# A change to a kernel

A Trainium2 kernel in raw Bass. Each change is traced through the code before it is run; then its result is given, and at the end why.

## The inputs

The reference program's inputs, by name, type and shape:

~~~text
x: float32 [3327, 256]
adj: float32 [3327, 3327]
L0_gnn_W: float32 [512, 256]
L0_gnn_a_w: float32 [256]
L0_gnn_a_b: float32 []
L0_gnn_fc_w: float32 [256, 256]
L0_gnn_fc_b: float32 [256]
L0_ffn_router_w: float32 [64, 256]
L0_ffn_w1: float32 [1024, 256]
L0_ffn_b1: float32 [1024]
L0_ffn_w2: float32 [256, 1024]
L0_ffn_b2: float32 [256]
L1_gnn_W_neigh: float32 [256, 256]
L1_gnn_b_neigh: float32 [256]
L1_gnn_W_self: float32 [256, 256]
L1_gnn_b_self: float32 [256]
L1_ffn_Wg: float32 [256, 8]
L1_ffn_bg: float32 [8]
L1_ffn_W1: float32 [8, 256, 1024]
L1_ffn_b1: float32 [8, 1024]
L1_ffn_W2: float32 [8, 512, 256]
L1_ffn_b2: float32 [8, 256]
~~~

## The kernel

This version passes the check below. Parts that the changes do not touch are left out, as marked.

~~~python
import math
from contextlib import ExitStack
import concourse.bass as bass
from concourse import mybir
ALU = mybir.AluOpType
ACT = mybir.ActivationFunctionType
AX_X = mybir.AxisListType.X
F32 = mybir.dt.float32
F16 = mybir.dt.float16
BF16 = mybir.dt.bfloat16
I32 = mybir.dt.int32
ds = bass.ds
P = 128
N = 3327
T = -(-N // P)
NP = T * P
D = 256
KD = D // P
# ... lines 19 to 27 left out
assert T % 2 == 0 and NP - N < P
ROW = D + 2
def wait(eng, sem, value):
    if not (isinstance(value, int) and value <= 0):
        eng.wait_ge(sem, value)
def steps(eng, body, first, last, total, unroll=2):
    assert (last - first) % unroll == 0 and unroll % 2 == 0
    for t in range(first):
        body(t, t % 2)
    with eng.Fori(first, last - unroll + 1, unroll) as i:
        for u in range(unroll):
            body(i + u, (first + u) % 2)
# ... lines 40 to 55 left out
def settled(eng, passed, *waits):
    for sem, count in waits:
        wait(eng, sem, count)
    eng.sem_inc(passed, 1)
class RowNorm:
    def __init__(self, nc, ctx, make, name, stats):
        sb = lambda n: ctx.enter_context(nc.sbuf_tensor(f"{name}_{n}", [P, T], F32))
# ... lines 63 to 69 left out
    def finish(self, dve):
        v = self.nc.vector
        step = Chain(dve, self.chain)
# ... lines 73 to 76 left out
        step.count = 3
# ... lines 78 to 81 left out
        step.count = 6
# ... lines 83 to 86 left out
        step(v.reciprocal(self.rstd[:, :], self.std[:, :]))
# ... lines 88 to 92 left out
        self.eng, self.sem, self.count = eng, sem, 0
# ... lines 94 to 109 left out
def blocks_at(t):
    return [t] if not isinstance(t, int) else BLOCK_AT.get(t, [])
def blocks_done(t, n):
    return t + n if not isinstance(t, int) else sum(len(BLOCK_AT[i]) for i in range(t)) + n
# ... lines 114 to 116 left out
def attention(nc, t, dram):
    with ExitStack() as ctx:
        sb = lambda n, s, d=F32: ctx.enter_context(nc.sbuf_tensor(n, s, d))
        sem = semaphores(nc, ctx)
        X, ident, stats, t_sq, parameters = t["X"], t["ident"], t["stats"], t["e_sq"], t
        G = sb("G", [P, T, 2 * D], F16)
        S2row = sb("S2row", [P, NP])
        S2low = sb("S2low", [P, NP])
        adjf = [sb(f"adjf{u}", [P, NP]) for u in range(2)]
        bias = [sb(f"maskbias{u}", [P, NP], BF16) for u in range(2)]
        score = [sb(f"score{u}", [P, NP]) for u in range(2)]
        probs = [sb(f"probs{u}", [P, NP]) for u in range(2)]
        PT = sb("PT", [P, 4, NP], F16)
# ... lines 130 to 153 left out
        PS = ctx.enter_context(nc.psum_tensor("PS", [P, 8, 512], F32))
# ... lines 155 to 167 left out
        g_done, g_hi, g_lo, s_ready, fcb_added = sem("a_g"), sem("a_ghi"), sem("a_glo"), sem("a_s"), sem("a_fcb")
        s_low, unit_set, f_squared, f_summed, f_rooted, f_chain = (sem("a_slow"), sem("a_unit"), sem("a_fsq"),
                                                                   sem("a_fsum"), sem("a_froot"), sem("a_fchain"))
        zeroed, spare_in, pad_set, mask_waits = sem("b_zeroed"), sem("b_spare"), sem("b_pad"), sem("b_mask_waits")
        adj_in = [sem(f"adj_in{u}") for u in range(2)]
        mask_ready, leaky_ready, masked_ready, shift_ready = sem("b_mask"), sem("b_leaky"), sem("b_masked"), sem("b_shift")
        probs_ready, turned, hi_ready, lo_ready = sem("b_probs"), sem("b_turned"), sem("b_hi"), sem("b_lo")
        pool_hi, pool_lo, exp_waits, add_waits = sem("b_pool_hi"), sem("b_pool_lo"), sem("b_exp_waits"), sem("b_add_waits")
        inverted, acc_ready, scale_ready, weighed = sem("b_inverted"), sem("b_acc"), sem("b_scale"), sem("b_weighed")
        x_ready, stats_done = sem("b_x"), sem("b_stats")
# ... lines 178 to 184 stand in the diff
        @block.sync
        def _(sp):
            sp.dma_start(fcw[:, :, :], dram["fcw"].rearrange("(k p) n -> p k n", p=P)).then_inc(fcw_in, 16)
            for n, (a, b) in enumerate(XG):
                sp.dma_start(xT[:, a:b, :, :], dram["xT"][:, a:b, :, :]).then_inc(xT_in[n], 16)
                sp.dma_start(X[:, a:b, :], dram["x"][:, a:b, :]).then_inc(x_in[n], 16)
            for u in range(2):
                sp.dma_start(adjf[u][:, :], adjv[u, :, :]).then_inc(adj_in[u], 16)
            sp.dma_start(t["b1c"][:, :], dram["b1c"]).then_inc(b1c_in, 16)
            sp.wait_ge(pad_set, 4)
# ... lines 195 to 200 stand in the diff
                        sp.wait_ge(mask_ready, t - 1)
                        sp.dma_start(adjf[u][:, :], adjv[t, :, :]).then_inc(adj_in[u], 16)
                    sp.dma_start(slots[t, :, :, :], blank[:, :].unsqueeze(1).to_broadcast([P, E1, ROW])
                                 ).then_inc(zeroed, 16)
                for n, at in enumerate(blocks_at(t - 3)):
# ... lines 206 to 212 stand in the diff
            for a, b in XG:
                pool.wait_ge(x_stats, b)
                fcb = dram["fcb"].unsqueeze(1).to_broadcast([P, b - a, D])
                pool.dma_start(X[:, a:b, :], fcb, accum_op=ALU.add).then_inc(fcb_added, 16)
            def shift(t, u):
                settled(pool, add_waits, (masked_ready, t + 1))
                nc.gpsimd.tensor_scalar(shift_by[u][:, :], rowmax[u][:, :], -1.0, LOG_P_SCALE,
                                        ALU.mult, ALU.add).then_inc(shift_ready, 1)
            def split(t, u, g):
                a, b = TG[g]
                settled(pool, add_waits, (hi_ready, NG * t + g + 1))
                nc.gpsimd.tensor_copy(PThi[u][:, a * P:b * P], raw[:, :]).then_inc(pool_hi, 1)
                settled(pool, add_waits, (pool_hi, t + 1))
# ... lines 226 to 237 stand in the diff
            act.dma_start(aw, dram["aw"]).then_inc(u_in, 16)
            act.dma_start(W[:, :, :], dram["W"].rearrange("(k p) n -> p k n", p=P)).then_inc(u_in, 16)
            act.dma_start(ident[:, :], dram["ident"]).then_inc(ident_in, 16)
            act.dma_start(ab[:, :], dram["ab"]).then_inc(ab_in, 16)
            def deviation(n):
                a, b = XG[n]
                act.wait_ge(var_done, n + 1)
                nc.scalar.activation(lstd[:, a:b], lvar[:, a:b], ACT.Sqrt).then_inc(std_done, 1)
            def row_back(c):
                a, b = CK[c]
# ... lines 248 to 256 left out
            def hi(t, u, g):
# ... lines 258 to 261 left out
                if g == 2:
                    settled(act, exp_waits, (pool_lo, t))
# ... lines 264 to 271 left out
            def square_block(t, n, at):
                settled(act, exp_waits, (block_in, 16 * blocks_done(t, n) + 16))
                nc.scalar.activation(block_of[:, :], block_of[:, :], ACT.Square,
                                     accum_out=t_sq[:, ds(at, 1)]).then_inc(block_squared, 1)
            def exponent(t, u):
                settled(act, exp_waits, (shift_ready, t + 1), (turned, NG * (t - 1)), (inverted, t - 1))
                nc.scalar.activation(probs[u][:, 0:N], score[u][:, 0:N], ACT.Exp, bias=shift_by[u][:, :],
                                     accum_out=total[u][:, :]).then_inc(probs_ready, 1)
            def iteration(t, u):
                first = isinstance(t, int) and t == 0
                if live(t):
                    hi(t, u, 0)
                if first:
                    hi(t, u, 1)
                    hi(t, u, 2)
                if live(t + 1):
                    exponent(t + 1, 1 - u)
                if live(t) and not first:
                    hi(t, u, 1)
                    hi(t, u, 2)
# ... lines 292 to 304 stand in the diff
                if isinstance(t, int) and t == T:
                    act.wait_ge(b1c_in, 16)
                    act.wait_ge(block_squared, BLOCKS)
                    nc.scalar.activation(block_of[:, 0:MF], parameters["b1c"][:, :], ACT.Square,
                                         accum_out=t_sq[:, B1_AT:B1_AT + 1]).then_inc(block_squared, 1)
            act.wait_ge(fcw_in, 16)
            nc.scalar.activation(probs[0][:, 0:KD * D], fcw[:, :, :].rearrange("p k d -> p (k d)"), ACT.Square,
                                 accum_out=fsq[:, :]).then_inc(f_squared, 1)
            deviation(0)
            act.wait_ge(f_summed, 1)
# ... lines 315 to 331 left out
        def _(dve):
# ... lines 333 to 336 left out
            for u in range(2):
                v.memset(probs[u][:, N:NP], 0.0).then_inc(pad_set, 1)
# ... lines 339 to 368 left out
            def leaky(t, u):
                settled(dve, mask_waits, (probs_ready, t - 1))
                v.scalar_tensor_tensor(score[u][:, 0:N], S2low[:, 0:N], S1low[:, ds(t, 1)], S2row[:, 0:N], ALU.add,
                                       ALU.max).then_inc(leaky_ready, 1)
# ... lines 373 to 382 left out
            def masked(t, u):
                settled(dve, mask_waits, (mask_ready, t + 1), (leaky_ready, t), (shift_ready, t - 1))
                v.tensor_tensor_reduce(score[u][:, 0:N], score[u][:, 0:N], bias[u][:, 0:N], 1.0, -2 * FAR,
                                       ALU.subtract, ALU.max, rowmax[u][:, :]).then_inc(masked_ready, 1)
# ... lines 387 to 401 left out
                v.scalar_tensor_tensor(X[:, t, :], acc[u][:, 0:D], rscale[u][:, :], X[:, t, :], ALU.mult,
                                       ALU.add).then_inc(x_ready, 1)
            def row_stats(t):
                dve.wait_ge(x_ready, t + 1)
                v.bn_stats(stats[:, t, :], X[:, t, :]).then_inc(stats_done, 1)
            def shift(t, u):
                dve.wait_ge(masked_ready, t + 1)
                v.tensor_scalar(shift_by[u][:, :], rowmax[u][:, :], -1.0, LOG_P_SCALE, ALU.mult,
                                ALU.add).then_inc(shift_ready, 1)
            def iteration(t, u):
# ... lines 412 to 424 stand in the diff
                    row_stats(t - 3)
                if first:
# ... lines 427 to 436 stand in the diff
            dve.wait_ge(fcw_in, 16)
            dve.wait_ge(mean_done, 1)
            for k in range(KD):
                v.scalar_tensor_tensor(fcwx[:, k, 0:D], psM[:, 0:D], -1.0 / D, fcw[:, k, :], ALU.mult,
                                       ALU.add).then_inc(centred, 1)
            dve.wait_ge(u_summed, 1)
            v.tensor_scalar(u_mean[:, :], psU[:, 0:2], -1.0 / D, None, ALU.mult).then_inc(u_added, 1)
            dve.wait_ge(u_added, 1)
            for k in range(KD):
# ... lines 446 to 486 left out
            shift(0, 0)
            leaky(1, 1)
            masked(1, 1)
            shift(1, 1)
            steps(dve, iteration, FIRST, LAST, TOTAL)
        @block.tensor
        def _(pe):
# ... lines 494 to 512 left out
            def turn(t, u, g):
                a, b = TG[g]
                if g == 0:
                    pe.wait_ge(probs_ready, t + 1)
                if g == 2:
                    wait(pe, hi_ready, NG * (t - 1) + 3)
                else:
                    wait(pe, lo_ready, 3 * t + (g == 3))
                for j in range(a, b):
                    mm = nc.tensor.transpose(psT[g % 3][:, (j - a) * P:(j - a + 1) * P],
                                             probs[u][:, j * P:(j + 1) * P], ident[:, :])
                mm.then_inc(turned, 1)
            def products(t, u, g):
                a, b = TG[g]
                if g == 2:
                    pe.wait_ge(pool_lo, t + 1)
                else:
                    pe.wait_ge(lo_ready, 3 * t + (1, 2, 0, 3)[g])
                if g == 0:
                    wait(pe, x_ready, t - 1)
                for j in range(a, b):
                    high, low = PThi[u][:, j * P:(j + 1) * P], PTlo[u][:, j * P:(j + 1) * P]
                    for n, (left, right) in enumerate(((high, G[:, j, 0:D]), (high, G[:, j, D:2 * D]),
                                                       (low, G[:, j, 0:D]))):
                        mm = nc.tensor.matmul(acc[u][:, 0:D], left, right, start=(j == 0 and n == 0),
                                              stop=(j == T - 1 and n == 2))
                if g == NG - 1:
                    mm.then_inc(acc_ready, 1)
            def iteration(t, u):
                if isinstance(t, int) and t == 0:
                    for g in range(NG):
                        turn(t, u, g)
                    products(t, u, 0)
                    products(t, u, 1)
                    return
                if live(t):
                    turn(t, u, 0)
                    turn(t, u, 1)
                if isinstance(t, int) and t == 1:
                    products(t - 1, 1 - u, 2)
                    turn(t, u, 2)
# ... lines 554 to 559 stand in the diff
                    turn(t, u, 2)
                if live(t - 1):
                    products(t - 1, 1 - u, 1)
                if live(t):
                    turn(t, u, 3)
                if live(t - 1):
                    products(t - 1, 1 - u, 2)
                    products(t - 1, 1 - u, 3)
            pe.wait_ge(unit_set, 1)
            pe.wait_ge(fcw_in, 16)
# ... lines 570 to 585 left out
            pe.wait_ge(row_copied, 2 * len(CK))
            pe.wait_ge(g_lo, T)
            steps(pe, iteration, FIRST, LAST, TOTAL)
E0 = 64
CAP = 256
CH = 2 * P
NCH = NP // CH
AHEAD = 5
E1 = 8
NADJ, NROW, COUNT_AT, TURN_ROWS_AT, ROUTE_AT = 4, 4, 8, 8, 18
# ... lines 596 to 602 stand in the diff
    with ExitStack() as ctx:
        sb = lambda n, s, d=F32: ctx.enter_context(nc.sbuf_tensor("c_" + n, s, d))
        sem = semaphores(nc, ctx)
        X, ident, stats = t["X"], t["ident"], t["stats"]
        norm = RowNorm(nc, ctx, sem, "r0_ln", stats)
        h = sb("r0_h", [P, 2, 2, D])
        hT = [sb(f"r0_hT{u}", [P, KD, CH]) for u in range(4)]
        room = t["W1"][:, :, :, :, :].rearrange("p e k w n -> p (e k w n)")
        used = [0]
        def part(size):
            used[0] += size
            return room[:, used[0] - size:used[0]]
        HT = [part(KD * NP).rearrange("p (k n) -> p k n", k=KD) for _ in range(2)]
# ... lines 616 to 641 left out
        chosen, earlier = sb("chosen", [P, T, E0], F16), sb("earlier", [P, T, E0], F16)
# ... lines 643 to 650 left out
        r_in, w1_in, w2_in, c_in = sem("c_r"), sem("c_w1"), sem("c_w2"), sem("c_c")
# ... lines 652 to 686 left out
        def fronts(c):
            first = AHEAD + 2 * c
            return range(min(first, NCH), min(first + 2, NCH))
        @block.sync
        def _(sp):
            sp.dma_start(w1[:, :, :], dram["ew"][:, W1_AT:W1_AT + 2, :]).then_inc(w1_in, 16)
            sp.dma_start(order[:, :], dram["order0"]).then_inc(c_in, 16)
            sp.dma_start(tri[:, :], dram["tri"]).then_inc(c_in, 16)
            sp.dma_start(ones[:, :], dram["ones"]).then_inc(c_in, 16)
            sp.dma_start(b2[:, :], dram["b2"]).then_inc(c_in, 16)
# ... lines 697 to 703 left out
            sp.wait_ge(c_in, 64)
# ... lines 705 to 735 left out
        def _(pe):
            def turn(q):
                pe.wait_ge(h_done, 2 * q + 2)
                wait(pe, hT_ready, q - 1)
                wait(pe, lo_ready, q - 1)
                for k in range(KD):
                    for s in range(2):
                        mm = nc.tensor.transpose(psT[q % 2][:, (2 * k + s) * P:(2 * k + s + 1) * P],
                                                 h[:, q % 2, s, k * P:(k + 1) * P], ident[:, :])
                mm.then_inc(turned, 1)
# ... lines 746 to 797 left out
            turn(0)
            turn(1)
            pe.wait_ge(r_in, 16)
            route(0)
            turn(2)
            route(1)
            for q in range(3, AHEAD):
                turn(q)
                route(q - 1)
            pe.wait_ge(w_lo, 1)
            pe.wait_ge(c_in, 64)
# ... lines 809 to 829 left out
            for slot in range(SLOTS):
# ... lines 831 to 835 left out
                    for q in fronts(c):
                        if b == 1:
                            turn(q)
# ... lines 839 to 948 left out
        def _(dve):
            v = nc.vector
            step = Chain(dve, chain)
            full = [P, T, E0]
# ... lines 953 to 1065 left out
            def largest(a, b):
# ... lines 1067 to 1069 left out
                step(op)
            def largest_keys(a, b):
                for i in range(a, b):
                    op = v.max(top_key[:, i, :], key[:, i, :])
                step(op)
# ... lines 1075 to 1098 left out
            dve.wait_ge(c_in, 64)
            second = wide(top[:, :, 1], full)
            for c in range(NCH):
# ... lines 1102 to 1120 left out
                if c == 5:
                    step(v.tensor_tensor(over[:, :, :], L[:, :, :], second, ALU.is_gt))
# ... lines 1123 to 1125 left out
                if c == 5:
                    step(v.tensor_tensor(key[:, :, :], key[:, :, :], over[:, :, :], ALU.max))
                    largest_keys(0, 13)
                if c == 6:
                    step(v.tensor_reduce(z[:, :], odds[:, :, :], AX_X, ALU.add))
                    step(v.reciprocal(rz[:, :], z[:, :]))
# ... lines 1132 to 1135 left out
                if c == 4:
                    v.tensor_tensor(odds[:, :, :], L[:, :, :], wide(top[:, :, 0], full), ALU.subtract).then_inc(exp_in, 1)
                    step(v.tensor_tensor(key[:, :, :], L[:, :, :], second, ALU.is_equal))
                if c == 5:
                    largest_keys(13, T)
                    v.tensor_tensor(chosen[:, :, :], key[:, :, :], wide(top_key[:, :, 1], full),
                                    ALU.is_ge).then_inc(chosen_ready, 1)
                if c == 6:
                    dve.wait_ge(prefixed, 1)
                    step(v.tensor_scalar(passed[:, :], psR[1][:, 0:E0], 2.0 * CAP, None, ALU.min))
                    v.tensor_tensor(earlier[:, :, :], passed[:, :].unsqueeze(1).to_broadcast(full),
                                    wide(ident[:, 0:T], full), ALU.mult).then_inc(earlier_ready, 1)
# ... lines 1148 to 1153 left out
                if c == 4:
                    step(v.tensor_tensor(key[:, :, :], key[:, :, :],
                                         order[:, :].unsqueeze(1).to_broadcast(full), ALU.mult))
                if c == 5:
                    dve.wait_ge(chosen_ready, 1)
                    dve.wait_ge(exp_out, 1)
                    step(v.tensor_tensor(key[:, :, :], odds[:, :, :], chosen[:, :, :], ALU.mult))
                if c == 7:
# ... lines 1162 to 1164 left out
                    step(v.tensor_reduce(kept[:, :], over[:, :, :], AX_X, ALU.add))
# ... lines 1166 to 1172 left out
def aggregation_and_experts(nc, t, dram, out):
    with ExitStack() as ctx:
        sb = lambda n, s, d=F32: ctx.enter_context(nc.sbuf_tensor(n, s, d))
        sem = semaphores(nc, ctx)
        X, H, own, ident = t["X"], t["H"], t["own"], t["ident"]
        room = sb("adj_room", [P, 2 * KD * F1 + NADJ * NP // 2])
# ... lines 1179 to 1181 left out
        adjh = [tiles16[:, q * NP:(q + 1) * NP] for q in ADJ_PLACE]
# ... lines 1183 to 1197 left out
        slot_i = sb("slot_i", [P, NROW, 2, 2], I32)
        W1, w_scale, HN_scale = t["W1"], t["w_scale"], t["HN_scale"]
        PS = ctx.enter_context(nc.psum_tensor("PS2", [P, 8, 512], F32))
# ... lines 1201 to 1203 left out
        def carve(size, dtype=F32):
            words = size if dtype == F32 else size // 2
            at[0] += words
            part = X[:, :, :].rearrange("p t d -> p (t d)")[:, at[0] - words:at[0]]
            return part if dtype == F32 else part.bitcast(dtype)
# ... lines 1209 to 1218 left out
        squares = rows[:, :, :, :, :].rearrange("p q u k n -> p (q u k n)")[:, 0:2 * F1]
        sumsq, size, rsize = ([sb(f"{n}{u}", [P, 1]) for u in range(2)] for n in ("sumsq", "size", "rsize"))
        sizes, y_scale = sb("sizes", [P, NS]), sb("y_scale", [P, NS])
        yw, bw, ys = ([carve(D) for _ in range(2)] for _ in range(3))
        over = carve(E1 * T).rearrange("p (e t) -> p e t", e=E1)
        passed = carve(NS * E1).rearrange("p (s e) -> p s e", s=NS)
        free += E1 * D + 4 * F1
        moved = tables[:, free:free + NS * E1].rearrange("p (s e) -> p s e", s=NS)
        reached = carve(E1 * E1).rearrange("p (a b) -> p a b", a=E1)
        expert, source = sb("expert", [P, NS], I32), sb("source", [P, NS], I32)
# ... lines 1229 to 1234 stand in the diff
        psX, psA = PS[:, 4, :], PS[:, 5, :]
        psY = [PS[:, 6 + u, :] for u in range(2)]
        adj_in = t["adj_in"]
        ones_set = sem("d_ones")
        acc_ready, deg_ready, rdeg_ready, out_ready, x_ready = (sem("d_acc"), sem("d_deg"), sem("d_rdeg"), sem("d_out"),
                                                                sem("d_x"))
        stats_done, moments_ready, std_ready, rstd_ready = (sem("d_stats"), sem("d_moments2"), sem("d_std2"),
                                                            sem("d_rstd2"))
        h_ready, h_turned, hT_ready, logits_done = sem("d_h2"), sem("d_h_turned"), sem("d_hT"), sem("d_logits")
        logits_taken, chain, chosen_ready, counted = (sem("d_taken"), sem("d_chain"), sem("d_chosen"), sem("d_counted"))
        placed_ready, counts_taken, place_kept = sem("d_placed"), sem("d_counts_taken"), sem("d_kept")
        gap_ready = sem("d_gap")
        slots_ready, token_ready, copy_ready = sem("d_slots"), sem("d_token"), sem("d_copy")
        scattered = [sem(f"d_scattered{q}") for q in range(NROW)]
        c_in, W2_in, b1_in, b2_in, x_stored = sem("f_in"), sem("f_W2"), sem("f_b1"), sem("f_b2"), sem("f_xstored")
# ... lines 1250 to 1255 stand in the diff
        squared, sized, act_scaled, actT_lo_ready, y_scaled = (sem("f_squared"), sem("f_sized"), sem("f_act_scaled"),
                                                               sem("f_aTlo"), sem("f_yscale"))
        size_kept = sem("f_size_kept")
        balanced, weighed, bw_ready = sem("f_balanced"), sem("f_weighed"), sem("f_bw")
        table_chain, total_ready, tables_ready = sem("f_chain"), sem("f_total"), sem("f_tables")
        stage_in, split_hi, split_done = sem("d_stage_in"), sem("d_split_hi"), sem("d_split")
        block = ctx.enter_context(nc.Block())
        adjv = dram["adjT"]
        TOTAL = T + 4
        src = dram["slot_rows"].rearrange("(s p) d -> s p d", p=P)
        E_TOTAL = NS + 3
        SPLIT_ORDER = [4, 5, 6, 7, 0, 1, 2, 3]
        def due(s):
            return not isinstance(s, int) or 0 <= s < NS
        def tile_expert(eng, s):
            return eng.value_load(expert[0:1, ds(s, 1)], min_val=0, max_val=E1 - 1)
        def last_tile_over(first, last):
            slots = range(first * 2 // NP, -(-last * 2 // NP))
            return max(max(i for i in range(T) if ADJ_PLACE[i % NADJ] == q) for q in slots)
        def live(i):
            return 0 <= i < T
        def loads_at(n):
            e = 0 if n == 0 else (n + 1) // 3
            return [e] if n == 0 or (n % 3 == 2 and e < E1) else []
        def splits_at(n):
            return [n // 3] if n % 3 == 1 and n // 3 < E1 else []
        def row_slot(i):
# ... lines 1283 to 1289 stand in the diff
                sp.wait_ge(x_ready, i + 2)
                sp.dma_start(rows_out[:, i:i + 2, :], X[:, i:i + 2, :]).then_inc(x_stored, 16)
                if i % 4 == 2:
                    e = i // 4
                    sp.dma_start(b1[:, e, :], dram["eb1"][:, e, :]).then_inc(b1_in, 16)
            sp.wait_ge(acc_ready, T)
# ... lines 1296 to 1302 stand in the diff
            sp.wait_ge(tables_ready, 1)
            def load(s, u):
                row_tile = sp.value_load(source[0:1, ds(s, 1)], min_val=0, max_val=SLOT_TILES - 1)
                wait(sp, x_turned, s - 1)
                wait(sp, taken, s - 1)
                sp.dma_start(xs[u][:, :], src[ds(row_tile, 1), :, :].rearrange("s p d -> p (s d)")
                             ).then_inc(x_in[u], 16)
            for s in range(NS):
                load(s, s % 2)
            sp.wait_ge(b1_in, 16 * E1)
            sp.wait_ge(b2_in, 16)
        @block.scalar
        def _(act):
# ... lines 1316 to 1337 left out
            def second_weights(e):
                act.wait_ge(split_done, E1)
                if e >= 2:
                    first, last = e * KF * D - 2 * KD * F1, (e + 1) * KF * D - 2 * KD * F1
                    act.wait_ge(acc_ready, last_tile_over(first, last) + 1)
# ... lines 1343 to 1373 left out
            for i in range(0, TOTAL, 2):
                for e in loads_at(i):
                    weight_load(e)
                if live(i - 2):
# ... lines 1378 to 1383 left out
                if live(i - 2):
# ... lines 1385 to 1401 left out
        def _(pe):
            def products(i, first, last):
                u = i % 2
                if first == 0:
                    pe.wait_ge(adj_in[i % NADJ], 16 * (i // NADJ) + 16)
                    wait(pe, out_ready, i - 1)
                for j in range(first, last):
                    left = (t["adj_early"][i] if i < NADJ else adjh[i % NADJ])[:, j * P:(j + 1) * P]
                    nc.tensor.matmul(acc[u][:, 0:D + 1], left, H[:, j, 0:D + 1], start=(j == 0), stop=False,
                                     skip_group_check=True)
                    mm = nc.tensor.matmul(acc[u][:, 0:D], left, H[:, j, D + 2:2 * D + 2], start=False, stop=(j == T - 1),
                                          skip_group_check=True)
                if last == T:
                    mm.then_inc(acc_ready, 1)
# ... lines 1416 to 1443 left out
            for i in range(0, TOTAL, 2):
                if live(i):
                    products(i, 0, COUNT_AT)
                if live(i - 4):
                    count(i - 4)
                if live(i):
                    products(i, COUNT_AT, T)
                    products(i + 1, 0, TURN_ROWS_AT)
                if live(i - 2):
                    turn_rows(i - 2)
                if live(i):
                    products(i + 1, TURN_ROWS_AT, ROUTE_AT)
                if live(i - 2):
                    route(i - 2)
                if live(i):
                    products(i + 1, ROUTE_AT, T)
# ... lines 1460 to 1470 left out
            def iteration(s, u):
# ... lines 1472 to 1491 left out
                if due(s - 2):
                    e = tile_expert(pe, s - 2)
                    if isinstance(s, int) and s == 2:
# ... lines 1495 to 1502 left out
            pe.wait_ge(tables_ready, 2)
# ... lines 1504 to 1509 left out
        def _(dve):
# ... lines 1511 to 1545 left out
            def two_best(i):
                at = i * 5
                done = [0]
                def step(instruction):
                    done[0] += 1
                    instruction.then_inc(chain, 1)
                    dve.wait_ge(chain, at + done[0])
# ... lines 1553 to 1557 left out
                for k in range(2):
                    src = (logits, rest)[k]
                    largest, hot = best[:, k, i:i + 2], one_hot[:, k, i:i + 2, :]
                    step(v.tensor_reduce(largest, src[:, :, :], AX_X, ALU.max))
                    step(v.tensor_tensor(score[:, :, :], src[:, :, :], wide(largest, pair), ALU.is_equal))
                    step(v.tensor_tensor(score[:, :, :], score[:, :, :], descending[:, :, :], ALU.mult))
                    step(v.tensor_reduce(rank[:, :], score[:, :, :], AX_X, ALU.max))
                    if k == 0:
                        step(v.tensor_tensor(hot, score[:, :, :], wide(rank[:, :], pair), ALU.is_equal))
                        step(v.scalar_tensor_tensor(rest[:, :, :], hot, -FAR * FAR, logits[:, :, :], ALU.mult, ALU.add))
                    else:
                        v.tensor_tensor(hot, score[:, :, :], wide(rank[:, :], pair), ALU.is_equal).then_inc(chosen_ready, 1)
# ... lines 1570 to 1602 left out
            for i in range(0, TOTAL, 2):
                if live(i - 2):
                    residual(i - 1)
                    row_norm(i - 2)
                if live(i - 4) and i < T:
                    write_slots(i - 4)
                if live(i - 2):
                    normalise(i - 2)
                if live(i - 4) and i >= T:
# ... lines 1612 to 1614 left out
                if live(i):
                    residual(i)
                if live(i - 2):
# ... lines 1618 to 1627 left out
            def iteration(s, u):
# ... lines 1629 to 1652 left out
                if due(s):
                    dve.wait_ge(squared, s + 1)
                    v.tensor_scalar(size[u][:, :], sumsq[u][:, :], 1.0 / (2 * FULL), TINY * TINY, ALU.mult,
                                    ALU.max).then_inc(sized, 1)
                    dve.wait_ge(sized, s + 1)
                    v.reciprocal(rsize[u][:, :], size[u][:, :]).then_inc(act_scaled, 1)
                    dve.wait_ge(silu_ready, s + 1)
                    dve.wait_ge(act_scaled, s + 1)
                    wait(dve, a_turned, s - 1)
                    v.scalar_tensor_tensor(act_sb[u][:, :], silu[u][:, :], rsize[u][:, :], hb[u][:, F1:2 * F1], ALU.mult,
# ... lines 1663 to 1669 stand in the diff
            step(v.tensor_tensor(over[:, :, :], wide(totals[:, :], [P, E1, T]), limits[:, :, :], ALU.is_gt))
            step(v.tensor_reduce(tiles[:, :], over[:, :, :], AX_X, ALU.add))
            step(v.tensor_tensor(reached[:, :, :], low[:, :, :], tiles[:, :].unsqueeze(1).to_broadcast([P, E1, E1]),
                                 ALU.mult))
            step(v.tensor_reduce(ends[:, :], reached[:, :, :], AX_X, ALU.add))
            v.tensor_scalar(move[:, :], tiles[:, :], -1.0, float(T), ALU.mult, ALU.add).then_inc(table_chain, 1)
            step.count += 1
            step(v.tensor_tensor(passed[:, :, :], tile_no[:, :, :],
                                 ends[:, :].unsqueeze(1).to_broadcast([P, NS, E1]), ALU.is_ge))
            v.tensor_reduce(expert_f[:, :], passed[:, :, :], AX_X, ALU.add).then_inc(table_chain, 1)
            step.count += 1
            step(v.tensor_tensor(moved[:, :, :], passed[:, :, :],
                                 move[:, :].unsqueeze(1).to_broadcast([P, NS, E1]), ALU.mult))
            step(v.tensor_reduce(shift[:, :], moved[:, :, :], AX_X, ALU.add))
            step(v.tensor_tensor(source_f[:, :], shift[:, :], tile_f[:, :], ALU.add))
# ... lines 1685 to 1690 stand in the diff
            for s in range(E_TOTAL):
                iteration(s, s % 2)
        @block.gpsimd
        def _(pool):
            def load(i):
                if live(i):
                    wait(pool, acc_ready, i - NADJ + 1 if i >= 2 * NADJ else 0)
                    pool.dma_start(adjh[i % NADJ][:, :], adjv[i, :, :]).then_inc(adj_in[i % NADJ], 16)
            def scatter(i):
                m = i // 2
# ... lines 1701 to 1704 left out
                for k in range(2):
                    for u in range(2):
                        pool.indirect_dma_start(out=dram["slot_rows"], in_=rows[:, row_slot(i), u, k, :], in_offset=None,
                                                out_offset=bass.IndirectOffsetOnAxis(ap=slot_i[:, row_slot(i), k, u:u + 1],
                                                                                     axis=0)).then_inc(scattered[row_slot(i)], 16)
            for i in range(NADJ, 2 * NADJ):
                load(i)
            for i in range(0, TOTAL, 2):
                for n in (i + NADJ - 1, i + NADJ):
                    if n >= 2 * NADJ:
                        load(n)
                if live(i - 4):
                    scatter(i - 4)
# ... lines 1718 to 1734 stand in the diff
                pool.wait_ge(stored[u], 16 * ((NS + 1 - u) // 2))
def gnn_program(nc, dram, out):
    with ExitStack() as ctx:
        sb = lambda n, s, d=F32: ctx.enter_context(nc.sbuf_tensor(n, s, d))
        t = {"X": sb("X", [P, T, D]), "ident": sb("ident", [P, P]), "stats": sb("stats", [P, T, 6]),
             "e_sq": sb("e_sq", [P, BLOCKS + 1]), "b1c": sb("b1c", [P, F0 // P])}
        attention(nc, t, dram)
        for name in ("HN_scale", "w_unscale", "w_scale", "w2_unscale", "w2_scale"):
            t[name] = sb(name, [P, 1])
        t["one_hot"] = sb("one_hot", [P, 2, T, E1])
# ... lines 1745 to 1753 left out
        first = t["W1"][:, :, :, :, :].rearrange("p e k w n -> p (e k w n)")
        t["adj_early"] = [first[:, i * NP:(i + 1) * NP] for i in range(NADJ)]
# ... lines 1756 to 1760 left out
def kernel(**inputs):
    import numpy as np
    import concourse.bacc as bacc
    from concourse.bass_utils import run_bass_kernel_spmd
    a = {k: np.asarray(v) for k, v in inputs.items()}
    full = lambda v, shape: np.ascontiguousarray(np.broadcast_to(v, shape))
    flip = lambda v: np.ascontiguousarray(v.T)
    adj = np.pad(a["adj"], ((0, NP - N), (0, NP - N)))
    adj_tiles = np.ascontiguousarray(adj.reshape(T, P, T, P).transpose(0, 3, 2, 1)).reshape(T, P, NP)
    arrays = {
        "x": np.ascontiguousarray(np.pad(a["x"], ((0, NP - N), (0, 0))).reshape(T, P, D).transpose(1, 0, 2)),
        "xT": np.ascontiguousarray(np.pad(a["x"], ((0, NP - N), (0, 0))).reshape(T, P, KD, P).transpose(3, 0, 2, 1)),
        "adj": adj,
        "W": np.ascontiguousarray(a["L0_gnn_W"]),
        "aw": full(a["L0_gnn_a_w"].reshape(1, D), (P, D)),
        "ab": full(a["L0_gnn_a_b"].reshape(1, 1), (P, 1)),
        "ident": np.eye(P, dtype=np.float32),
        "fcw": np.ascontiguousarray(a["L0_gnn_fc_w"]),
        "fcb": full(a["L0_gnn_fc_b"], (P, D)),
        "rwT": flip(a["L0_ffn_router_w"]),
        "order0": full(np.arange(E0, 0, -1, dtype=np.float32) / (2 * E0), (P, E0)),
        "tri": np.triu(np.ones((P, P), np.float16), 1),
        "ones": np.ones((P, P), np.float16),
        "b1c": flip(a["L0_ffn_b1"].reshape(MF, P)),
        "b2": full(a["L0_ffn_b2"], (P, D)),
        "adjT": adj_tiles,
        "Wg": a["L1_ffn_Wg"],
        "bg": full(a["L1_ffn_bg"], (P, 2, E1)),
        "desc1": full(np.arange(E1, 0, -1, dtype=np.float32), (P, 2, E1)),
        "region": full(NP * np.arange(E1, dtype=np.float32), (P, 2, E1)),
# ... lines 1791 to 1796 stand in the diff
        "ew": np.ascontiguousarray(np.concatenate([
            a["L1_ffn_W1"].reshape(E1, KD, P, 2 * F1).transpose(2, 0, 1, 3).reshape(P, E1 * KD, 2 * F1),
            a["L1_ffn_W2"].reshape(E1, KF, P, D).transpose(2, 0, 1, 3).reshape(P, E1, KF * D),
            a["L0_ffn_w1"].T.reshape(KD, P, F0).transpose(1, 0, 2),
            a["L0_ffn_w2"].T.reshape(MF, P, D).transpose(1, 0, 2).reshape(P, 2, MF // 2 * D),
            np.stack([a["L1_gnn_W_self"].T.reshape(KD, P, D), a["L1_gnn_W_neigh"].T.reshape(KD, P, D)], axis=1
                     ).transpose(2, 0, 1, 3).reshape(P, 1, KD * 2 * D)], axis=1)),
        "eb1": full(a["L1_ffn_b1"], (P, E1, 2 * F1)),
        "eb2": full(a["L1_ffn_b2"], (P, E1, D)),
        "b_self": full(a["L1_gnn_b_self"], (P, D)),
        "b_neigh": full(a["L1_gnn_b_neigh"], (P, D)),
    }
    nc = bacc.Bacc("TRN2", target_bir_lowering=False, num_devices=1)
    dram = {k: nc.dram_tensor(k + "_dram", v.shape, mybir.dt.from_np(v.dtype), kind="ExternalInput").ap()
# ... lines 1811 to 1817 stand in the diff
~~~

## The check

Each version is built for the chip and then run in the instruction-level simulator with its race detector on. The run must end, and the outputs must be finite and agree with the reference within bounds. A version can fail by a data race, a semaphore race, a deadlock, NaN or inf, wrong values, a read of memory that it has not written, or a refusal by the build. The simulator fills memory that was never written with NaN and refuses most reads of bytes that still belong to an earlier tile. The race detector takes semaphore waits and drains, with what follows from them, as order. Queue order serves between TensorE's matmuls and transposes, except in the row-tile case below; on another engine it does not order a compute instruction's write after an earlier compute instruction's read, whatever the distance. It also counts as data races, when nothing orders them, two engines on one PSUM bank and 32-partition quadrant, reads included; two matmuls from different row tiles of one tiling mode into one bank and quadrant; and two Pool instructions in which different Q7 cores both read or both write the same 16 partitions, the cores being counted from each operand's start partition. A wait on an engine's compute instruction covers its earlier compute instructions. Most reads of SBUF or PSUM bytes last written under another tensor's name are refused, padding included.

## Change 1, to the kernel above

~~~diff
--- before.py
+++ after.py
@@ -178,7 +178,7 @@
         block_in, block_squared, b1c_in = sem("b_block_in"), sem("b_block_squared"), sem("b_b1c_in")
         block = ctx.enter_context(nc.Block())
         adjv = dram["adj"].rearrange("(t p) j -> t p j", p=P)
-        slots = dram["slot_rows"].rearrange("(t s p) d -> t p s d", p=P, s=E1)
+        slots = dram["slot_rows"][0:E1 * NP, :].rearrange("(t s p) d -> t p s d", p=P, s=E1)
         FIRST, LAST, TOTAL = 4, T - 4, T + 3
         def live(t):
             return not isinstance(t, int) or 0 <= t < T
@@ -195,6 +195,7 @@
             sp.dma_start(blank[:, D:D + 1], dram["spare"]).then_inc(spare_in, 16)
             sp.wait_ge(spare_in, 16)
             sp.wait_ge(adj_in[1], 16)
+            sp.dma_start(dram["slot_rows"][E1 * NP:SLOT_TILES * P, :], dram["unused_rows"]).then_inc(zeroed, 16)
             def load(t, u):
                 if live(t):
                     if not isinstance(t, int) or t > 1:
@@ -206,7 +207,7 @@
                     wait(sp, block_squared, blocks_done(t - 3, n))
                     sp.dma_start(block_of[:, :].unsqueeze(1), dram["ew"][:, ds(at, 1), :]).then_inc(block_in, 16)
             steps(sp, load, FIRST, LAST, T + 3)
-            sp.wait_ge(zeroed, 16 * T)
+            sp.wait_ge(zeroed, 16 * T + 16)
         @block.gpsimd
         def _(pool):
             pool.wait_ge(adj_in[1], 16)
@@ -226,12 +227,10 @@
                 nc.gpsimd.tensor_tensor(PTlo[u][:, a * P:b * P], raw[:, :], PThi[u][:, a * P:b * P],
                                         ALU.subtract).then_inc(pool_lo, 1)
             def iteration(t, u):
-                if isinstance(t, int) and t == 0:
+                if live(t):
                     split(t, u, 2)
-                if live(t + 2):
+                if live(t + 2) and not (isinstance(t, int) and t == 0):
                     shift(t + 2, u)
-                if live(t) and not (isinstance(t, int) and t == 0):
-                    split(t, u, 2)
             steps(pool, iteration, FIRST, LAST, TOTAL)
         @block.scalar
         def _(act):
@@ -292,13 +291,18 @@
                 if first:
                     hi(t, u, 3)
                     no_edge(2, 0)
+                second = isinstance(t, int) and t == 1
+                if second:
+                    square_block(0, 0, blocks_at(0)[0])
                 for n, at in enumerate(blocks_at(t)):
-                    if n == 0:
+                    if n == 0 and not first and not second:
                         square_block(t, n, at)
                 if live(t) and not first:
                     hi(t, u, 3)
                 if live(t + 3):
                     no_edge(t + 3, 1 - u)
+                if second:
+                    square_block(t, 0, blocks_at(t)[0])
                 for n, at in enumerate(blocks_at(t)):
                     if n == 1:
                         square_block(t, n, at)
@@ -412,13 +416,14 @@
                 first = isinstance(t, int) and t == 0
                 if isinstance(t, int) and t == 2:
                     dve.wait_ge(fcb_added, 16 * len(XG))
-                if live(t + 2) and not first:
-                    masked(t + 2, u)
                 if live(t - 2):
                     residual(t - 2, u)
                 if live(t):
                     lo(t, u, 0)
                     invert_total(t, u)
+                if live(t + 2) and not first:
+                    leaky(t + 2, u)
+                if live(t):
                     lo(t, u, 1)
                     row_scale(t, u)
                 if live(t - 3):
@@ -427,10 +432,10 @@
                     leaky(t + 2, u)
                 if live(t):
                     lo(t, u, 3)
+                if live(t + 2):
+                    masked(t + 2, u)
                 if first:
-                    masked(t + 2, u)
-                if live(t + 3):
-                    leaky(t + 3, 1 - u)
+                    shift(t + 2, u)
             dve.wait_ge(u_in, 32)
             for m in range(2 * KD):
                 v.tensor_tensor_reduce(uj[m], W[:, m, :], aw, 1.0, 0.0, ALU.mult, ALU.add, uw[:, m:m + 1]).then_inc(u_done, 1)
@@ -554,6 +559,26 @@
                     products(t - 1, 1 - u, 3)
                     turn(t, u, 3)
                     return
+                if isinstance(t, int) and t == 2:
+                    products(t - 1, 1 - u, 0)
+                    products(t - 1, 1 - u, 1)
+                    turn(t, u, 0)
+                    turn(t, u, 1)
+                    products(t - 1, 1 - u, 2)
+                    turn(t, u, 2)
+                    products(t - 1, 1 - u, 3)
+                    turn(t, u, 3)
+                    return
+                if isinstance(t, int) and t == 3:
+                    products(t - 1, 1 - u, 0)
+                    turn(t, u, 0)
+                    turn(t, u, 1)
+                    products(t - 1, 1 - u, 1)
+                    turn(t, u, 2)
+                    products(t - 1, 1 - u, 2)
+                    turn(t, u, 3)
+                    products(t - 1, 1 - u, 3)
+                    return
                 if live(t - 1):
                     products(t - 1, 1 - u, 0)
                 if live(t):
@@ -596,7 +621,8 @@
 F1 = 512
 KF = F1 // P
 NS = (2 * NP - E1) // P + E1
-SLOT_TILES = E1 * T
+UNUSED = NS - 2 * T
+SLOT_TILES = E1 * T + UNUSED
 assert NS * P >= 2 * NP
 assert NCH * CH == NP and AHEAD < NCH
 def capacity_ffn(nc, t, dram):
@@ -1229,6 +1255,7 @@
         limits, tile_no, low = sb("limits", [P, E1, T]), sb("tile_no", [P, NS, E1]), sb("low", [P, E1, E1])
         tile_f, expert_f, shift, source_f = (sb(n, [P, NS]) for n in ("tile_f", "expert_f", "shift", "source_f"))
         totals, tiles, ends, move = (sb(n, [P, E1]) for n in ("totals", "tiles", "ends", "move"))
+        same, store_at, store_after = sb("same", [P, NS]), sb("store_at", [P, NS]), sb("store_after", [P, NS], I32)
         kept, balance, weight = sb("kept", [P, NS, 2]), sb("balance", [P, NS]), sb("weight", [P, NS])
         place_i = sb("place_i", [P, NS], I32)
         psHE = [PS[:, 2 * u:2 * u + 2, :].rearrange("p b n -> p (b n)") for u in range(2)]
@@ -1250,6 +1277,7 @@
         x_in = [sem(f"f_x{u}") for u in range(2)]
         stored = [sem(f"f_stored{u}") for u in range(2)]
         lo_ready, taken, place_ready = sem("f_lo"), sem("f_kept"), sem("f_place")
+        store_waits = sem("f_store_waits")
         x_turned, hi_ready, hid_ready, hb_ready, silu_ready, act_ready = (sem("f_xt"), sem("f_xT"), sem("f_h"), sem("f_hb"),
                                                                           sem("f_silu"), sem("f_act"))
         a_turned, actT_ready, y_ready, yw_ready, ys_ready = (sem("f_at"), sem("f_aT"), sem("f_y"), sem("f_yw"), sem("f_ys"))
@@ -1283,7 +1311,8 @@
             return (i // 2) % NROW
         @block.sync
         def _(sp):
-            for to, name in ((limits, "limits"), (tile_no, "tile_no"), (tile_f, "tile_f"), (low, "low")):
+            for to, name in ((limits, "limits"), (tile_no, "tile_no"), (tile_f, "tile_f"), (low, "low"),
+                             (store_at, "store_at")):
                 sp.dma_start(to[...], dram[name]).then_inc(c_in, 16)
             rows_out = out[0:NP, :].rearrange("(t p) d -> p t d", p=P)
             for i in range(0, T, 2):
@@ -1296,7 +1325,7 @@
             for e in (6, 7):
                 sp.dma_start(b1[:, e, :], dram["eb1"][:, e, :]).then_inc(b1_in, 16)
             sp.dma_start(b2[:, :, :], dram["eb2"]).then_inc(b2_in, 16)
-            sp.wait_ge(c_in, 64)
+            sp.wait_ge(c_in, 80)
             sp.wait_ge(x_stored, 16 * (T // 2))
             for q in range(NROW):
                 sp.wait_ge(scattered[q], 64 * ((T // 2 + NROW - 1 - q) // NROW))
@@ -1663,7 +1692,7 @@
                                            ALU.mult).then_inc(act_ready, 1)
                     v.tensor_scalar(sizes[:, ds(s, 1)], size[u][:, :], t["w2_unscale"][:, :], None, ALU.mult).then_inc(size_kept, 1)
             step = Chain(dve, table_chain)
-            dve.wait_ge(c_in, 64)
+            dve.wait_ge(c_in, 80)
             dve.wait_ge(x_stored, 16 * (T // 2))
             dve.wait_ge(total_ready, 1)
             step(v.tensor_copy(totals[:, :], psR[:, 0:E1]))
@@ -1685,6 +1714,10 @@
             v.tensor_scalar(source[:, :], source_f[:, :], float(SLOT_TILES - 1), None, ALU.min).then_inc(tables_ready, 1)
             v.tensor_scalar(expert[:, :], expert_f[:, :], float(E1 - 1), None, ALU.min).then_inc(tables_ready, 1)
             dve.wait_ge(tables_ready, 2)
+            step(v.tensor_tensor(same[:, 3:NS], expert_f[:, 3:NS], expert_f[:, 2:NS - 1], ALU.is_equal))
+            step(v.scalar_tensor_tensor(same[:, 3:NS], expert_f[:, 3:NS], E1 - 0.5, same[:, 3:NS], ALU.is_gt, ALU.max))
+            v.scalar_tensor_tensor(store_after[:, 3:NS], same[:, 3:NS], -16.0, store_at[:, 3:NS], ALU.mult,
+                                   ALU.add).then_inc(tables_ready, 1)
             rows_lo(0, 0)
             rows_lo(1, 1)
             dve.wait_ge(b1_in, 16 * E1)
@@ -1718,17 +1751,23 @@
             for q in range(NROW):
                 pool.wait_ge(scattered[q], 64 * ((T // 2 + NROW - 1 - q) // NROW))
             def store(s, u):
+                if s > 2:
+                    other_expert = pool.value_load(store_after[0:1, s:s + 1], min_val=16, max_val=16 * ((NS + 1) // 2))
                 pool.wait_ge(bw_ready, s + 1)
                 pool.wait_ge(yw_ready, s + 1)
+                wait(pool, stored[u], 16 * (s // 2))
                 nc.gpsimd.tensor_tensor(ys[u][:, :], yw[u][:, :], bw[u][:, :], ALU.add).then_inc(ys_ready, 1)
                 pool.wait_ge(ys_ready, s + 1)
                 pool.wait_ge(place_ready, s + 1)
-                if s > 0:
-                    pool.wait_ge(stored[1 - u], 16 * ((s + 1) // 2))
+                if s > 2:
+                    settled(pool, store_waits, (stored[1 - u], other_expert))
+                elif s > 0:
+                    pool.wait_ge(stored[1 - u], 16)
                 pool.indirect_dma_start(out=out, in_=ys[u][:, :], in_offset=None,
                                         out_offset=bass.IndirectOffsetOnAxis(ap=place_i[:, s:s + 1], axis=0),
                                         compute_op=ALU.add).then_inc(stored[u], 16)
             pool.wait_ge(x_stored, 16 * (T // 2))
+            pool.wait_ge(tables_ready, 3)
             for s in range(NS):
                 store(s, s % 2)
             for u in range(2):
@@ -1791,6 +1830,10 @@
         "spare": np.arange(NP, NP + P, dtype=np.float32).reshape(P, 1),
         "places": np.ascontiguousarray(np.broadcast_to(np.arange(NP, dtype=np.float32).reshape(T, P).T[:, :, None], (P, T, 2))),
         "tile_f": full(np.arange(NS, dtype=np.float32), (P, NS)),
+        "store_at": full(np.array([16 * ((n + 1) // 2) for n in range(NS)], np.float32), (P, NS)),
+        "unused_rows": np.concatenate([
+            np.zeros((UNUSED * P, D), np.float32), NP + P + np.arange(UNUSED * P, dtype=np.float32)[:, None],
+            np.zeros((UNUSED * P, 1), np.float32)], axis=1),
         "low": full(np.tril(np.ones((E1, E1), np.float32)), (P, E1, E1)),
         "limits": full(P * np.arange(T, dtype=np.float32), (P, E1, T)),
         "tile_no": full(np.arange(NS, dtype=np.float32)[:, None], (P, NS, E1)),
@@ -1811,7 +1854,7 @@
             for k, v in arrays.items()}
     dram["W2_parts"] = nc.dram_tensor("W2_parts", (P, E1, 2, KF * D), F16, kind="Internal").ap()
     dram["slot_rows"] = nc.dram_tensor("slot_rows", (SLOT_TILES * P, ROW), F32, kind="Internal").ap()
-    out = nc.dram_tensor("out_dram", (NP + P, D), F32, kind="ExternalOutput").ap()
+    out = nc.dram_tensor("out_dram", (NP + P + UNUSED * P, D), F32, kind="ExternalOutput").ap()
     gnn_program(nc, dram, out)
     r = run_bass_kernel_spmd(nc, [{k + "_dram": v for k, v in arrays.items()}], core_ids=[0])
     return r.results[0]["out_dram"][:N]
~~~

### Trace

1. Hunks in order.
- `slots` is cut to `E1 * NP` rows.
- SP gains a DMA of `unused_rows` on `zeroed`; the final wait becomes `16 * T + 16`.
- Pool: `split` now precedes `shift`, and `shift(2)` is dropped.
- ACT: `square_block` of steps 0 and 1 moves into step 1 (`block_in`, `block_squared`).
- DVE: `leaky(t + 2)` moves to mid-iteration and `masked(t + 2)` to the end; `shift(2)` is added (`leaky_ready`, `masked_ready`, `shift_ready`, `score`, `bias`).
- PE: new `t == 2` and `t == 3` branches.
- `UNUSED`, `SLOT_TILES`; new `same`, `store_at`, `store_after`, `store_waits`; `c_in` 64 to 80.
- Three DVE table instructions; `tables_ready` reaches 3.
- `store`: a `value_load`, a wait on `stored[u]`, a register-valued wait on `stored[1 - u]`.
- Host arrays; `out` grows.

2. Numbers. T = 26, NP = 3328, NS = 6648 // 128 + 8 = 59, UNUSED = 7, SLOT_TILES = 215. `unused_rows` is [896, 258] and fills rows 26624 to 27519, disjoint from `slots`. Its indices run 3456 to 4351 and `out` has 4352 rows. `zeroed` gets 27 DMAs, 432 = 16·26 + 16, the full total. `c_in` gets five DMAs, 80.

3. Does `masked` still wait for its own `leaky`? The unchanged line is `settled(dve, mask_waits, (mask_ready, t + 1), (leaky_ready, t), (shift_ready, t - 1))`. `leaky(t)` raises `leaky_ready` to t + 1, so the wait covers only `leaky(t - 1)`. The write of `score[u]` by `leaky(t)` needs another cover.

New order at t ≥ 1: `leaky(t + 2)`, `lo(t, u, 1)`, `row_scale`, `row_stats(t - 3)`, `lo(t, u, 3)`, `masked(t + 2)`. The rule "A wait on an engine's compute instruction covers its earlier compute instructions" needs a wait on a DVE instruction issued after `leaky(t + 2)`.
- `row_stats` waits on `x_ready` ≥ t − 2, raised by `residual(t - 3)` one iteration earlier.
- At t = 0 the passing code already runs `leaky(2)`, `lo(0, 0, 3)`, `masked(2)`. There `turn(0, 0, 3)` waits for `lo_ready` ≥ 1, raised by `lo(0, 0, 0)` before `leaky(2)`. That chain does not cover it, so a cover exists elsewhere.
- The bodies of `lo`, `row_scale` and `invert_total` are left out.
- `mask_ready` ≥ t + 3 comes from `no_edge(t + 2)` on ACT, issued in iteration t − 1, before `leaky(t + 2)`.
- `shift_ready` ≥ t + 1 is `shift(t)`, also earlier.

The passing prologue also runs `leaky(1, 1)` directly followed by `masked(1, 1)`, whose wait is `leaky_ready` ≥ 1. The Trainium skill, "VectorE: DVE Perf Modes", states that a same-engine read after a write needs a semaphore. So value 1 must mean `leaky(1)`: tile 0 evidently does not raise `leaky_ready`, and `leaky(t)` raises it to t. This corrects the opening count: `(leaky_ready, t)` covers `leaky(t)` itself. Calls stay in the order 1, 2, 3 … 25, and the suspicion closes.

4. `leaky(t + 2, u)` overwrites `score[u]`, read by `exponent(t)`: `(probs_ready, t + 1)` covers it. `shift(2)` on DVE waits for `masked_ready` ≥ 3. It overwrites `shift_by[0]`, read by `exponent(0)`, which `leaky(2)` already waited for. `shift_ready` gets 1, 2, 3 from DVE. Pool's first increment, `shift(3)`, waits for `masked_ready` ≥ 4; `masked(3)` waits only for `shift_ready` ≥ 2, so value 3 needs an order. `leaky(3)` waits for `probs_ready` ≥ 2, which is `exponent(1)` and needs only value 2. DVE issues `shift(2)` before `masked(3)`, and the wait on `masked(3)` covers earlier DVE instructions, so value 4 follows value 3.

5. Deadlock in attention? ACT iteration t runs `exponent(t + 1)`, needing `shift(t + 1)` from Pool iteration t − 1, after `split(t - 1)` and `masked(t + 1)` at the end of DVE iteration t − 1. That follows `lo(t - 1, 3)`, which depends on `hi(t - 1, 3)` from ACT iteration t − 1. All of these point backwards.

PE's new branches stand after the general `if live(t): turn(t, u, 0); turn(t, u, 1)`? The hunk context shows them after `products(t - 1, 1 - u, 3)`, `turn(t, u, 3)`, `return` of the `t == 1` branch. That branch follows the lines
`if live(t):` / `turn(t, u, 0)` / `turn(t, u, 1)`,
which run for every live t ≥ 1. At t = 2 and t = 3 the new branches call `turn(t, u, 0)` and `turn(t, u, 1)` a second time.

6. Running t = 2 by hand, with NG = 4 (groups 0 to 3). `turned` is 8 after t = 1.
- General lines: `turn(2, 0, 0)` gives 9, `turn(2, 0, 1)` gives 10; both wait for `lo_ready` ≥ 6.
- New branch: `products(1, 1, 0)` and `products(1, 1, 1)` need `lo_ready` 4 and 5, already met.
- `turn(2, 0, 0)` again: `probs_ready` ≥ 3 and `lo_ready` ≥ 6 are already met, so it rewrites `psT[0]` and gives `turned` = 11. `turn(2, 0, 1)` rewrites `psT[1]`, giving 12.

The reader of `psT[0]` for tile 2 is `hi(2, 0, 0)` on ACT, and probably `lo(2, 0, 0)`; their waits are left out, but by the count `NG * t + g + 1` used for `hi_ready` they are released at 9. The second write follows no wait on `hi_ready` ≥ 9 or `lo_ready` ≥ 7. A PE write and an ACT read of one PSUM bank are therefore unordered. The Trainium skill, "PSUM — Partial Sum Buffer", states that two engines on one bank and quadrant collide. After that `turned` runs 2 ahead, then 4 ahead after t = 3. So `hi(2, 0, 2)` is released by the repeated group 0, before `turn(2, 0, 2)` writes `psT[2]`, another unordered pair. No deadlock follows, since extra increments only release waits early.

7. `square_block` at step 1: block 0 of step 0, then step 1's blocks in order. SP loads them at t + 3 behind `mask_ready` ≥ 2 and ≥ 3 (`no_edge(2)`, step 0), so they arrive; the counts are unchanged.

8. Tables. `same` reads `expert_f`, covered by `tables_ready` ≥ 2; `step` chains the three instructions. Columns 3 to 58 of `store_after` are written and read for s > 2 behind `tables_ready` ≥ 3. At s = 3 the values are 32 or 16. With the relaxed wait, two accumulating scatters into `out` overlap, on rows chosen by data. Tiles past the end read `source` clamped to 214, so they could repeat indices. This is a possible race, far later in the run.

9. Weighing. The repeated transposes at t = 2 are in the instruction stream on every schedule and come early in attention. The unordered PSUM access to `psT[0]` should be met before any wait sees the surplus `turned` values. A semaphore complaint on `turned` ranks second, the scatter overlap third. The forecast is a data race.

Verdict before the run: it fails with a data race (chance of passing: 7 in 100).

### Result

The version failed with a data race.

~~~text
PsumBankConflict: PSUM bank conflict (core 0): PE WRITE(PS) and the earlier DVE READ(PS) both use PSUM bank 0, partitions 0-31, and nothing orders them: the earlier instruction is DVE instruction #149 and engine PE is only synchronized with DVE instructions through #145.
Prior Instruction I-913 : DVE TensorTensor wait:S[b_hi]>=9 out=[dt.float16@PT_set+3328:[[13312, 128], [1, 1024]]] in=[dt.float32@PS_set:[[4096, 128], [1, 1024]], dt.float16@PT_set:[[13312, 128], [1, 1024]]] op=AluOpType.subtract  update:S[b_lo]++1
Current Instruction I-1511 :  PE Matmult wait:S[b_lo]>=6 out=[dt.float32@PS_set:[[4096, 128], [1, 128]]] in=[dt.float32@ident_set:[[128, 128], [1, 128]], dt.float32@probs0_set:[[3328, 128], [1, 128]]] start_tensor_calc=True stop_tensor_calc=True is_transpose=True tile_size=(128, 128) tile_position=(0, 0) 
~~~

## Trying a fix

Step 6 found it: I-1511 is the repeated `turn(2, 0, 0)`, waiting for `b_lo` ≥ 6 and writing bank 0. I-913, released at `b_hi` ≥ 9, is `lo(2, 0, 0)`, DVE #149; PE is ordered only through #145. The same repeat stands at t = 3.

~~~diff
--- before.py
+++ after.py
@@ -551,5 +551,5 @@
                     products(t, u, 1)
                     return
-                if live(t):
+                if live(t) and not (isinstance(t, int) and t in (2, 3)):
                     turn(t, u, 0)
                     turn(t, u, 1)
~~~

Each group of tiles 2 and 3 is now transposed once, in the new branches' order, so `turned` again gains 4 per tile and each wait means its own group. The waits of `turn` and `products` point at earlier work, so no deadlock is expected. Left-out waits on `bias` and `score`, and the relaxed scatters behind `store_after`, were never reached and may hide a second fault; they are the main risk. Chance of passing: 77 in 100.

The patched version passed the check.

The run confirms that one guard on the general turns clears the refusal; the patched version was not run on a chip. It cures the fault and adds no wait: tiles 2 and 3 now follow the new branches' order. That I-913 is `lo(2, 0, 0)` was a guess at left-out lines. The phrase "were never reached", written before that run, is too wide: DVE issues the `leaky` and `masked` calls of tiles 2 and 3 before `lo(2, u, 0)`.

## Why change 1 failed

Two engines on one PSUM bank and quadrant need an order; the check says so, and the Trainium skill, "PSUM — Partial Sum Buffer", agrees. Before the change `turn`'s wait for `3 * t + (g == 3)` sufficed: for groups 0 and 1 it covers the previous tile's last `lo`, for group 3, which shares `psT[0]`, this tile's `lo` of group 0, and each turn ran once.

A chip is exposed too: that page states that overlapping accesses raise `PSUM_COLLISION` and colliding reads return wrong data (not run).

The trace in hindsight. The forecast was right. Steps 5 and 6 decided it. The message names the DVE read, which step 6 called "probably `lo`". The surplus on `turned` was not reached, and the repair removes it.

Step 8 is false in "read `source` clamped to 214, so they could repeat indices". Past the end, `source` = s + 208 − used tiles. With at least 52 tiles used, these are distinct values from 208 to at most 214, assuming the left-out totals count two experts per row.

Step 3's `leaky_ready` count and step 6's reader waits rested on left-out lines. The patched version keeps the lines of steps 3, 4, 7 and 8 and passes, which settles them only for the simulator and this run's inputs. The scatter overlap stays in it unchanged.

To carry over. When a special-case branch with an early `return` is added to an engine's iteration, list every call that runs for that index, including the lines above the branch. Check that no PSUM write or semaphore increment is repeated by accident: a repeated write needs an order after the bank's earlier readers, and a repeated increment must be one that the waits count.
